# Gated delta attention, two expert layers and a gated mix layer

A Trainium2 kernel in Tile, and a series of changes to it. Each change is traced through the code, then its result is given.

The kernel updates an activation `xT` of 1024 tokens by 256 channels through four phases: `attention` over 16 heads, `experts64`, `gated_mix` and `experts8`. Before each later phase, `conditioned` multiplies the sigmoid of `xT` by a ratio that `ratio_piece` made from forward and backward scans and left in DRAM, and splits the product into high and low parts for TensorE. In `attention`, generator streams such as `decays`, `keys`, `prepare` and `invert` are interleaved over units of one head and one half, sharing PSUM banks and SBUF slots by tag. Tile derives waits from the recorded reads and writes of each tile, and grants a slot once the earlier tile in it has been released by all its accessors.

## The inputs

The reference program's inputs, by name, type and shape:

~~~text
x: float32 [4, 256, 256]
fside_BxSxS_0: float32 [4, 256, 256]
cond_512: float32 [4, 64]
L0_cond_w: float32 [256]
L0_cond_u: float32 [256]
L0_attn_w_qkv: float32 [256, 8192]
L0_attn_w_z: float32 [256, 4096]
L0_attn_w_b: float32 [256, 32]
L0_attn_w_a: float32 [256, 32]
L0_attn_conv_w: float32 [8192, 4]
L0_attn_dt_bias: float32 [32]
L0_attn_a_log: float32 [32]
L0_attn_norm_w: float32 [128]
L0_attn_w_out: float32 [4096, 256]
L0_cond2_w: float32 [256]
L0_cond2_u: float32 [256]
L0_ffn_gate_w: float32 [64, 256]
L0_ffn_gate_bias: float32 [64]
L0_ffn_w1: float32 [64, 64, 256]
L0_ffn_w2: float32 [64, 256, 64]
L0_ffn_shared_up: float32 [256, 256]
L0_ffn_shared_down: float32 [256, 256]
L1_cond_w: float32 [256]
L1_cond_u: float32 [256]
L1_attn_W_in: float32 [1024, 256]
L1_attn_conv_w: float32 [512, 512]
L1_attn_W_x: float32 [160, 512]
L1_attn_W_dt: float32 [512, 128]
L1_attn_b_dt: float32 [512]
L1_attn_D: float32 [512]
L1_attn_W_out: float32 [256, 512]
L1_cond2_w: float32 [256]
L1_cond2_u: float32 [256]
L1_ffn_w_router: float32 [256, 8]
L1_ffn_w_fc: float32 [8, 256, 256]
L1_ffn_w_proj: float32 [8, 256, 256]
~~~

## The kernel

This version passes the check below. Parts that the changes do not touch are left out, as marked.

~~~python
from contextlib import ExitStack
import numpy as np
import concourse.bass as bass
import concourse.tile as tile
from concourse import mybir
from concourse._compat import with_exitstack
F32 = mybir.dt.float32
F32R = mybir.dt.float32r
BF16 = mybir.dt.bfloat16
AF = mybir.ActivationFunctionType
ALU = mybir.AluOpType
AX = mybir.AxisListType
PSUM = bass.MemoryType.PSUM
DRAM = bass.MemoryType.DRAM
P = 128
B, T, C = 4, 256, 256
NTOK = B * T
NH = 16
BIG = 3.0e38
IDENT, LT, SL, MASK = range(4)
GROUP, HALVES = 2, 2
UNITS = GROUP * HALVES
PENDING = 9
VO, ACC, VN, TWICE = 2, 2, 1, ("wkq",)
OO, RE, ST, ZS = 2, 1, 1, 1
BANKS = {"keys": 1, "prepare": 2, "values": 1, "complete": 1, "finish": 2, "output": 1}
AHEAD = 7
KEPT, BACK, KQ = 3, 2, 2
KEPT_SHAPES = {"attn0": (P, 4, P), "attn1": (P, 4, P), "kq": (P, 2, 2, P), "k_tok": (P, 2, P)}
EARLY = 2
URGENT = None
def _constants():
    r = np.arange(P)[:, None]
    c = np.arange(P)[None, :]
    m = np.zeros((P, 4, P), np.float32)
    m[:, IDENT] = r == c
    m[:, LT] = r <= c
    m[:, SL] = r > c
    m[:, MASK] = np.where(r > c, -1.0e30, 0.0)
    return m
def _indicators():
    m = np.zeros((32, 4, P), np.float32)
    for p in range(4):
        m[3 + 3 * p : 6 + 3 * p, p] = -1.0
    return m.reshape(32, 4 * P)
def _lower8():
    g = np.arange(8)
    m = (g[None, :] < g[:, None]).astype(np.float32)
    return np.ascontiguousarray(np.broadcast_to(m[None], (P, 8, 8)))
def _rows(a, n=P):
    k = a.shape[0] // n
    return np.ascontiguousarray(a.reshape(k, n, *a.shape[1:]).swapaxes(0, 1))
def _all(a):
    return np.ascontiguousarray(np.broadcast_to(a[None], (P, *a.shape)))
def _lay_out(i):
# ... lines 56 to 94 left out
    return d
def _over(ap, axis, n):
    ap = ap.unsqueeze(axis)
    shape = list(ap.shape)
    shape[axis] = n
    return ap.to_broadcast(shape)
class Unit:
    def __init__(self, group, h, s, at, w):
        self.group, self.h, self.s, self.w = group, h, s, w
        self.tag = f"{h}_{s}"
        self.cols = slice(s * 512, s * 512 + 512)
        self.at = slice(at * 8, at * 8 + 8)
class Group:
    def __init__(self, g):
        self.tag = f"g{g}"
        self.units = []
        for h in range(g * GROUP, g * GROUP + GROUP):
            w = {}
            for s in range(HALVES):
                self.units.append(Unit(self, h, s, len(self.units), w))
class Program:
    def __init__(self, ctx, tc, t):
        self.ctx, self.tc, self.nc, self.t = ctx, tc, tc.nc, t
        nc = self.nc
        keep = self.keep = ctx.enter_context(tc.tile_pool(name="keep", bufs=1))
        def load(name, engine=None):
            src = t[name]
            to = keep.tile(list(src.shape), F32, name=f"sb_{name}", tag=name)
            (engine or nc.sync).dma_start(out=to, in_=src)
            return to
        self.cond = load("cond", nc.scalar)
        self.wu = load("wu", nc.scalar)
        self.xT = keep.tile([P, 2, NTOK], F32, name="sb_xT", tag="xT")
# ... lines 128 to 132 left out
        self.act = [
            keep.tile([P, 2, NTOK], F32R, name=f"act{n}", tag=f"act{n}") for n in ("hi", "lo")
        ]
        self.neghalf = keep.tile([P, 4], F32, name="neghalf", tag="neghalf")
        nc.vector.memset(self.neghalf, -0.5)
        self.dram = ctx.enter_context(tc.tile_pool(name="dram", bufs=1, space=DRAM))
        self.rpool = ctx.enter_context(tc.tile_pool(name="rpool", bufs=2))
        self.scr = ctx.enter_context(tc.tile_pool(name="scr", bufs=1))
        self.ratios = [
            self.dram.tile([P, 2, NTOK], F32, name=f"ratio{c}", tag=f"ratio{c}") for c in range(4)
        ]
    def split(self, x, hi, lo, first, second):
        if first is self.nc.scalar:
            first.copy(hi, x)
        else:
            first.tensor_scalar(hi, x, 1.0, 0.0, ALU.mult, ALU.add)
        second.tensor_tensor(lo, x, hi.bitcast(F32), ALU.subtract)
    def product(self, ps, pairs, start=True, stop=True):
        n = len(pairs)
        for k, ((ah, al), (bh, bl)) in enumerate(pairs):
            mm = self.nc.tensor.matmul
            mm(ps, ah, bh, start=start and k == 0, stop=False)
            mm(ps, ah, bl, start=False, stop=False)
            mm(ps, al, bh, start=False, stop=stop and k == n - 1)
    def const(self, at):
        return self.ident if at == IDENT else self.consts[:, at, :]
    def cond_scalars(self):
        nc, keep = self.nc, self.keep
        tf = keep.tile([P, B], F32, name="tf", tag="tf")
        nc.vector.tensor_reduce(tf, self.cond, AX.X, ALU.add)
        nc.scalar.activation(tf, tf, AF.Sigmoid)
        tfd = keep.tile([P, B], F32, name="tfd", tag="tfd")
        nc.vector.tensor_scalar(tfd, tf, 0.5, 0.5, ALU.mult, ALU.add)
        self.tfo = keep.tile([P, B], F32, name="tfo", tag="tfo")
        nc.vector.tensor_scalar(self.tfo, tf, 0.2, 0.8, ALU.mult, ALU.add)
        self.ntfo = keep.tile([P, B], F32, name="ntfo", tag="ntfo")
        nc.vector.tensor_scalar_mul(self.ntfo, self.tfo, -1.0)
        ew = keep.tile([P, 4, 2], F32, name="ew", tag="ew")
        nc.scalar.activation(ew, self.wu[:, :, 0, :], AF.Exp)
        nc.scalar.activation(ew, ew, AF.Exp, scale=-1.0)
        self.decay = keep.tile([P, 4, 2, B], F32, name="decay", tag="decay")
        nc.vector.tensor_tensor(
            self.decay, _over(ew, 3, B), tfd[:, None, None, :].to_broadcast([P, 4, 2, B]), ALU.mult
        )
    def both_ways(self, c, cc, b, E, F, G):
        nc = self.nc
        at = slice(b % 2 * T, b % 2 * T + T) if E.shape[2] > T else slice(0, T)
        decay = self.decay[:, c, cc, b : b + 1]
        for j in range(2):
            x, fw, bw = (a[:, j, at] for a in (E, F, G))
            every = decay.to_broadcast([P, T])
            nc.vector.tensor_tensor_scan(fw, every, x, 0.0, ALU.mult, ALU.add)
            nc.vector.tensor_tensor_scan(bw[:, ::-1], every, x[:, ::-1], 0.0, ALU.mult, ALU.add)
        fw, bw = F[:, :, at.start : at.stop - 1], G[:, :, at.start + 1 : at.stop]
        nc.vector.scalar_tensor_tensor(fw, bw, decay, fw, ALU.mult, ALU.add)
    def ratio_piece(self, c, cc, b):
        nc = self.nc
        cols = slice(b * T, b * T + T)
        def new(n, shape=(P, 2, T)):
            return self.scr.tile(list(shape), F32, name=f"{n}_{c}_{cc}_{b}", tag=n)
        f = self.rpool.tile([P, T], F32, name=f"f_{c}_{cc}_{b}", tag="f")
        nc.sync.dma_start(out=f, in_=self.t["fT"][:, cc, cols])
        E, X, F, G = (new(n) for n in ("rE", "rX", "rF", "rG"))
        nc.sync.dma_start(out=E, in_=self.ek[cc][:, :, cols])
        if c == 1:
            nc.sync.dma_start(out=X[:, 0], in_=self.euk[cc][:, cols])
        else:
            u = self.wu[:, c, 1, cc : cc + 1]
            nc.vector.tensor_scalar(X[:, 0], f, u, 30.0, ALU.add, ALU.min)
            nc.scalar.activation(X[:, 0], X[:, 0], AF.Exp)
        nc.gpsimd.tensor_tensor(X[:, 1], X[:, 0], f, ALU.mult)
        self.both_ways(c, cc, b, E, F, G)
        nc.gpsimd.tensor_tensor(F, F, X, ALU.add)
        den, num = F[:, 0], F[:, 1]
        nc.vector.tensor_scalar_max(den, den, 1e-8)
        nc.vector.reciprocal(den, den)
        nc.vector.scalar_tensor_tensor(
            num, num, self.tfo[:, b : b + 1], den, ALU.mult, ALU.mult
        )
        nc.sync.dma_start(out=self.ratios[c][:, cc, cols], in_=num)
    def ratio_pieces(self, c):
        return [(c, cc, b) for b in range(B) for cc in range(2)]
    def first_act(self):
        nc, scratch = self.nc, self.scratch
        self.ek = [self.dram.tile([P, 2, NTOK], F32, name=f"ek{k}", tag=f"ek{k}") for k in range(2)]
        self.euk = [self.dram.tile([P, NTOK], F32, name=f"euk{k}", tag=f"euk{k}") for k in range(2)]
# ... lines 219 to 225 left out
        def load_f(name, cc, s):
            f = scratch("back_kq", name, [P, 512], 2)
            nc.sync.dma_start(out=f, in_=self.t["fT"][:, cc, halves[s]])
            return f
        def exp_u(c, cc, f, x):
            nc.vector.tensor_scalar(x, f, self.wu[:, c, 1, cc : cc + 1], 30.0, ALU.add, ALU.min)
            nc.scalar.activation(x, x, AF.Exp)
        for s in range(2):
            for cc in range(2):
                name = f"{cc}{s}"
                f = load_f(f"f{name}", cc, s)
                E = scratch("o", f"E{name}", [P, 2, 512], OO)
                X, F, G = (scratch("R", f"{n}{name}", [P, 2, 512], PENDING) for n in "XFG")
# ... lines 239 to 242 left out
                for x in (E, X):
                    nc.gpsimd.tensor_tensor(x[:, 1], x[:, 0], f, ALU.mult)
                nc.sync.dma_start(out=self.ek[cc][:, :, halves[s]], in_=E)
                for b in (2 * s, 2 * s + 1):
# ... lines 247 to 271 left out
    def conditioned(self, c, pool):
        nc = self.nc
        self.actT = pool.tile([P, 2, NTOK], F32, name=f"actT{c}", tag="actT")
        for half in range(2):
            cols = slice(half * 512, half * 512 + 512)
            for cc in range(2):
                ratio = pool.tile([P, 512], F32, name=f"rat{c}_{half}{cc}", tag=f"rat{half}{cc}")
                nc.sync.dma_start(out=ratio, in_=self.ratios[c][:, cc, cols])
                to = self.actT[:, cc, cols]
                nc.scalar.activation(to, self.xT[:, cc, cols], AF.Sigmoid)
                nc.vector.tensor_tensor(to, to, ratio, ALU.mult)
                hi, lo = (a[:, cc, cols] for a in self.act)
                self.split(to, hi, lo, nc.scalar, nc.vector)
    def gates(self):
        nc, keep, scratch = self.nc, self.keep, self.scratch
        shape = [P, 2, 2, 32, 2]
        self.nbeta = keep.tile(shape, F32, name="nbeta", tag="nbeta")
        self.eG = keep.tile(shape, F32, name="eG", tag="eG")
        self.decE = keep.tile(shape, F32, name="decE", tag="decE")
        self.G = self.dram.tile([2, P, 3, P], BF16, name="G", tag="G")
        na = keep.tile([P, 32], F32, name="na", tag="na")
        nc.scalar.activation(na, self.dta[:, 1, :], AF.Exp)
        nc.vector.tensor_scalar_mul(na, na, -1.0)
        def flat(x):
            return x.rearrange("p n h b -> p (n h b)")
        for s in range(2):
# ... lines 298 to 338 left out
            )
            bank = scratch("finish", f"rows{s}", [P, 512], BANKS["finish"], self.psum)
            rows, fromstart, toend = (bank[:, k * P : k * P + P] for k in range(3))
            nc.tensor.matmul(rows, y, self.const(LT), start=True, stop=True)
            nc.tensor.matmul(fromstart, self.const(LT), y, start=True, stop=True)
            nc.tensor.matmul(toend, self.const(SL), y, start=True, stop=True)
            parts = scratch("U", f"G{s}", [P, 3, P], 1, dtype=BF16)
            left = e
# ... lines 347 to 351 left out
            nc.sync.dma_start(out=self.G[s], in_=parts)
            nc.scalar.activation(flat(self.eG[:, s]), fromstart, AF.Exp)
            nc.scalar.activation(flat(self.decE[:, s]), toend, AF.Exp)
            yield
    def decay_operands(self):
        nc, keep = self.nc, self.keep
        self.identb = keep.tile([P, P], BF16, name="identb", tag="identb")
        self.maskb = keep.tile([P, P], BF16, name="maskb", tag="maskb")
        nc.vector.tensor_copy(self.identb, self.const(IDENT))
        nc.vector.tensor_copy(self.maskb, self.const(MASK))
        self.gl = [keep.tile([P, P], BF16, name=f"gl{n}", tag=f"gl{n}") for n in range(4)]
        self.gr = [keep.tile([P, 512], BF16, name=f"gr{n}", tag=f"gr{n}") for n in range(4)]
        self.T64 = [keep.tile([P, 8, 64], F32, name=f"T64_{n}", tag=f"T64_{n}") for n in range(2)]
        indic = self.scratch("acc", "indic", [32, 512], ACC)
        nc.scalar.dma_start(out=indic, in_=self.t["indic"])
        self.ones = keep.tile([P, 1], F32, name="ones", tag="ones")
        nc.gpsimd.memset(self.ones, 1.0)
        for n in range(4):
            nc.gpsimd.memset(self.gl[n], 0.0)
            nc.gpsimd.memset(self.gl[n][:3, :], 1.0)
            nc.gpsimd.memset(self.gr[n], 0.0)
            nc.scalar.copy(self.gr[n][:32, :], indic)
        for n in range(2):
            nc.gpsimd.memset(self.T64[n][:64], 0.0)
    def attention(self, between):
        nc, tc = self.nc, self.tc
        with ExitStack() as es:
            self.psum = es.enter_context(tc.tile_pool(name="psum", bufs=1, space=PSUM))
            self.ap = es.enter_context(tc.tile_pool(name="ap", bufs=1))
            def load(name, to):
                nc.scalar.dma_start(out=to, in_=self.t[name])
                return to
# ... lines 384 to 386 left out
            self.ident = self.keep.tile([P, P], F32, name="ident", tag="ident")
            nc.gpsimd.tensor_copy(self.ident, self.consts[:, IDENT, :])
            first, gates = self.first_act(), self.gates()
            next(first)
            self.decay_operands()
            next(gates)
            next(first)
            next(gates)
            groups = [Group(g) for g in range(NH // GROUP)]
            units = [u for g in groups for u in g.units]
            self.kept = [
                [
                    {
                        name: self.dram.tile(list(shape), F32, name=f"{name}_{h}_{x}", tag=f"{name}_{h}_{x}")
# ... lines 401 to 406 left out
            def together(*streams):
                streams = list(streams)
                while streams:
                    streams = [x for x in streams if next(x, self) is not self]
            def prepared(n):
                if units[n].s == 0:
                    yield from self.urgent(self.decays(units[n : n + HALVES]))
                yield from self.prepare(units[n])
            together(self.decays(units[:4:2]), self.lead(units[0], "keys", "prepare"), self.lead(units[2], "values", "output"))
            next(first)
            together(self.decays(units[1:4:2]), self.lead(units[1], "keys", "prepare"), self.lead(units[3], "values", "output"))
            together(self.keys(units[UNITS]))
# ... lines 419 to 442 left out
    def scratch(self, tag, name, shape, bufs, pool=None, dtype=F32):
        return (pool or self.ap).tile(shape, dtype, name=f"{name}_first", tag=tag, bufs=bufs)
    def tile(self, u, shape, name, bufs=1, dtype=F32):
        return self.ap.tile(shape, dtype, name=f"{name}_{u.tag}", tag=name, bufs=bufs)
    def bank(self, u, use, shape=(P, 512)):
        return self.psum.tile(list(shape), F32, name=f"{use}_{u.tag}", tag=use, bufs=BANKS[use])
    def weights(self, u, *names):
        nc = self.nc
        if u.s:
            return
        for name in names:
            raw = self.tile(u, [P, 2, 256], "raw", bufs=2)
            nc.sync.dma_start(out=raw, in_=self.t[name][u.h])
            bufs = 2 if name in TWICE else 1
            u.w[name] = [
                self.tile(u, [P, 2, 256], name + n, bufs=bufs, dtype=F32R) for n in ("hi", "lo")
            ]
            self.split(raw, *u.w[name], nc.gpsimd, nc.gpsimd)
    def convolved(self, u, use, wT, at, ci):
        nc = self.nc
# ... lines 463 to 465 left out
        acc = self.tile(u, [P, 2, T], "acc", ACC)
# ... lines 467 to 477 left out
    def square(self, u, x, total):
        sq = self.tile(u, [P, P], "sq")
        self.nc.scalar.activation(sq, x, AF.Square, accum_out=total)
    def decays(self, units):
        nc = self.nc
        for u in units:
            u.decays = []
            for n in range(2):
                at = 2 * u.s + n
                gl, gr = self.gl[at], self.gr[at]
                rows = self.G[u.s, n * 64 + 4 * u.h : n * 64 + 4 * u.h + 4]
                nc.sync.dma_start(out=gl[3:15, :], in_=rows.rearrange("p k t -> (p k) t"))
                nc.sync.dma_start(
                    out=gr[:3, :].rearrange("k (p t) -> k p t", p=4),
                    in_=rows.rearrange("p k t -> k p t"),
                )
                ps = self.bank(u, "prepare", (P, 4, P))
                nc.tensor.matmul(ps, self.identb, _over(self.maskb, 1, 4), start=True, stop=False)
                flat = ps.rearrange("p q d -> p (q d)")
                nc.tensor.matmul(flat, gl, gr, start=False, stop=True)
                u.decays.append(self.tile(u, [P, 4, P], f"attn{n}", KEPT))
                nc.scalar.activation(u.decays[n], ps, AF.Exp)
        yield
    def lead(self, u, keys, prepare):
        yield from self.keys(u, keys)
        yield from self.prepare(u, prepare)
    def keys(self, u, use="keys"):
        nc, h = self.nc, u.h
        self.weights(u, "wkq")
        u.kq = [self.tile(u, [P, 2, 2, P], f"kq{n}", KQ) for n in range(2)]
        for j, first in enumerate((NH, 0)):
            acc = self.convolved(u, use, u.w["wkq"], j, first + h)
            for n in range(2):
                nc.scalar.activation(u.kq[n][:, :, j, :], acc[:, :, n * P : n * P + P], AF.Silu)
            yield
        nc.sync.dma_start(out=self.kept[u.s][h]["kq"], in_=u.kq[1])
    def prepare(self, u, use="prepare"):
# ... lines 515 to 517 left out
        def new(*args, **kw):
            return self.tile(u, *args, **kw)
        if u is u.group.units[0]:
            u.group.Rd = self.tile(u.group, [P, 32, 32], "Rd")
# ... lines 522 to 524 left out
        for b in range(2):
            nc.tensor.transpose(sums[:, b * P : b * P + P], kq[0][:, b, 0, :], ident)
        nc.scalar.copy(k_tok, sums[:, : 2 * P].rearrange("p (b d) -> p b d", b=2))
        nc.sync.dma_start(out=self.kept[s][h]["k_tok"], in_=k_tok)
        ss = sums[:, 2 * P : 2 * P + 8].rearrange("p (n b j) -> p n b j", n=2, b=2)
        for n in range(2):
            sq = new([P, 2, 2, P], "sq")
            nc.scalar.activation(sq, kq[n], AF.Square)
            for b in range(2):
                for j in range(2):
                    nc.tensor.matmul(
                        ss[:, n, b, j : j + 1], sq[:, b, j, :], self.ones, start=True, stop=True
                    )
        yield
# ... lines 539 to 542 left out
        u.qeps = new([P, 2, 2, 2], "qeps", PENDING + 1)
        nc.gpsimd.tensor_copy(u.qeps, _over(q2, 2, 2))
        nc.vector.reciprocal(n2, k2)
        nc.gpsimd.tensor_tensor(n1, k2, self.neghalf.rearrange("p (n b) -> p n b", n=2), ALU.pow)
        u.minus = new([P, 2, 2], "minus", PENDING + 1)
        nc.vector.scalar_tensor_tensor(u.minus, k2, -1.0, n1, ALU.mult, ALU.mult)
        c1 = new([P, 2, 2, 2], "c1", 2)
        nc.gpsimd.tensor_tensor(c1, _over(n2, 2, 2), self.nbeta[:, s, :, heads, :], ALU.mult)
        u.cE = new([P, 2, 2], "cE", PENDING + 1)
        nc.gpsimd.tensor_tensor(u.cE, c1[:, 0], self.decE[:, s, 0, heads, :], ALU.mult)
        u.eG = self.eG[:, s, 1, heads, :]
        yield
        u.R = new([P, 8, P], "R", PENDING)
        attn = u.decays
        for n in range(2):
            at = attn[n]
            c = c1[:, n].rearrange("p v b -> p (v b)")
            nc.gpsimd.tensor_tensor(at, at, _over(c, 2, P), ALU.mult)
        yield
        for n in range(2):
            ps = self.bank(u, use)
            for b in range(2):
                nc.tensor.matmul(
                    ps[:, b * 256 : b * 256 + 256],
                    kq[n][:, b, 0, :],
                    kq[n][:, b].rearrange("p j d -> p (j d)"),
                    start=True,
                    stop=True,
                )
            psv = ps.rearrange("p (b j d) -> p b j d", b=2, j=2)
            at = attn[n].rearrange("p (v b) d -> p v b d", v=2)
            r = u.R[:, 4 * n : 4 * n + 4].rearrange("p (v b) d -> p v b d", v=2)
            nc.vector.tensor_tensor(r, _over(psv[:, :, 0, :], 1, 2), at, ALU.mult)
            nc.vector.tensor_tensor(at, _over(psv[:, :, 1, :], 1, 2), at, ALU.mult)
            nc.sync.dma_start(out=self.kept[s][h][f"attn{n}"], in_=attn[n])
            yield
# ... lines 579 to 582 left out
    def urgent(self, steps):
        while True:
            with self.tc.high_priority(URGENT):
                if next(steps, self) is self:
                    return
            yield
    def invert(self, g):
        nc = self.nc
        def new(name, shape=(P, 32, 32), bufs=1, tag=None):
            name, tag = f"{name}_{g.tag}", tag or name
            return self.ap.tile(list(shape), F32, name=name, tag=tag, bufs=bufs)
        R = new("Rt")
        nc.vector.transpose(R, g.Rd.rearrange("p a i -> p i a"))
        Y = new("Y")
        nc.gpsimd.memset(Y, 0.0)
        nc.gpsimd.memset(Y.rearrange("p i c -> p (i c)")[:, ::33], 1.0)
        yield
        for m in range(31):
            shape = [P, 31 - m, m + 1]
            size = shape[1] * shape[2]
            tmp = new("tmp", (P, 256))[:, :size].rearrange("p (i c) -> p i c", c=m + 1)
            below = Y[:, m + 1 :, : m + 1]
            nc.vector.tensor_tensor(
                tmp,
                R[:, m + 1 :, m : m + 1].to_broadcast(shape),
                Y[:, m : m + 1, : m + 1].to_broadcast(shape),
                ALU.mult,
            )
            nc.vector.tensor_tensor(below, below, tmp, ALU.add)
            if m % 3 == 2:
                yield
        g.T32, g.X32 = new("T32"), new("X32")
# ... lines 615 to 621 left out
    def values(self, u):
        nc, h = self.nc, u.h
        self.weights(u, "wv")
        vo = u.vo = [self.tile(u, [P, 2, 2, P], f"vo{n}", VO) for n in range(2)]
        for v in range(2):
# ... lines 627 to 630 left out
            for n in range(2):
                for b in range(2):
                    at = (2 * n + b) * P
                    nc.tensor.transpose(
                        ps[:, at : at + P], acc[:, b, n * P : n * P + P], self.const(IDENT)
                    )
# ... lines 637 to 642 left out
    def complete(self, u):
        nc, h, s, g = self.nc, u.h, u.s, u.group
        ident = self.const(IDENT)
        def new(*args, **kw):
            return self.tile(u, *args, **kw)
        def lv():
            return self.bank(u, "complete", (P, 4, P))
# ... lines 650 to 655 left out
        for q in range(2):
            at = slice(32 * q, 32 * q + 32)
            nc.sync.dma_start(out=T64[at, :, at], in_=T32[at])
        def small(lo, size):
            return lv().rearrange("p a d -> p (a d)")[lo : lo + size, : 8 * size].rearrange(
                "p (a d) -> p a d", a=8
            )
        def blocks(out, lhsT, rhs):
            for a in range(8):
                nc.tensor.matmul(out[:, a, :], lhsT[:, a, :], rhs[:, a, :], start=True, stop=True)
        U = new([P, 8, 32], "U")
# ... lines 667 to 692 left out
    def finish(self, u):
        nc, h, s = self.nc, u.h, u.s
        ident = self.const(IDENT)
        def new(*args, **kw):
            return self.tile(u, *args, **kw)
        def lv():
            return self.bank(u, "finish", (P, 4, P))
        X, vo = u.R, u.vo
        o = u.o = new([P, 2, 2, 2, P], "o", OO)
        def problems(lhsT, rhs):
            ps = lv()
            for p in range(4):
                nc.tensor.matmul(ps[:, p, :], lhsT(p), rhs[:, p, :], start=True, stop=True)
            return ps
        def vob(x):
            return x.rearrange("p v b d -> p (v b) d")
        def vb(x):
            return x.rearrange("p (v b) d -> p v b d", v=2)
        def norm(n):
            rs = new([P, 4], "rs", 2)
            on = vob(o[:, n])
            for p in range(4):
                self.square(u, on[:, p, :], rs[:, p : p + 1])
            qeps = u.qeps[:, n].rearrange("p v b -> p (v b)")
            nc.vector.scalar_tensor_tensor(rs, rs, 1.0 / P, qeps, ALU.mult, ALU.add)
            nc.gpsimd.tensor_tensor(rs, rs, self.neghalf, ALU.pow)
            nc.gpsimd.tensor_tensor(on, on, _over(rs, 2, P), ALU.mult)
# ... lines 720 to 742 left out
        def with_state(j):
            ps = lv()
            flat = ps.rearrange("p q d -> p (q d)")
            for b in range(2):
                nc.tensor.matmul(
                    flat[:, b * 256 : b * 256 + 256],
                    u.back["kq"][:, b, j, :],
                    state[:, b].rearrange("p v d -> p (v d)"),
                    start=True,
                    stop=True,
                )
            return ps.rearrange("p (b v) d -> p v b d", b=2)
# ... lines 755 to 780 left out
    def output(self, u):
        nc = self.nc
        self.weights(u, "wz")
        if not u.s:
            u.w["wo"] = self.tile(u, [P, 2, 256], "wo")
            nc.sync.dma_start(out=u.w["wo"], in_=self.t["wo"][u.h])
        zs = self.tile(u, [P, 2, 512], "zs", ZS)
# ... lines 788 to 801 left out
        for cc in range(2):
# ... lines 803 to 810 left out
            yield
    def linear(self, ps, wT, at, rhs, cols, start=True, stop=True):
        pairs = [
            ([x[:, k, at * P : at * P + P] for x in wT], [x[:, k, cols] for x in rhs])
            for k in range(rhs[0].shape[1])
        ]
        self.product(ps, pairs, start, stop)
    def ranks(self, pool, x, lower8):
        nc = self.nc
        gt = pool.tile([P, 8, 8, 8], F32, name="rk_gt", tag="rk_gt")
        eq = pool.tile([P, 8, 8, 8], F32, name="rk_eq", tag="rk_eq")
        rank = pool.tile([P, 8, 8], F32, name="rk", tag="rk")
        other, own = _over(x, 2, 8), _over(x, 3, 8)
        nc.vector.tensor_tensor(gt, other, own, ALU.is_gt)
        nc.vector.tensor_tensor(eq, other, own, ALU.is_equal)
        nc.vector.tensor_tensor(eq, eq, _over(lower8, 1, 8), ALU.mult)
        nc.vector.tensor_tensor(gt, gt, eq, ALU.add)
        nc.vector.tensor_reduce(rank, gt, AX.X, ALU.add)
        return rank
    def logits(self, pool, w, n):
        ps = pool.tile([P, 512], F32, name="logits", tag="tr")
        for t in range(8):
            for k in range(2):
                self.nc.tensor.matmul(
                    ps[:, t * n : t * n + n],
                    self.actT[:, k, t * P : t * P + P],
                    w[:, k, :],
                    start=k == 0,
                    stop=k == 1,
                )
        return ps[:, : 8 * n].rearrange("p (t e) -> p t e", e=n)
    def by_expert(self, psp, pool, w, n):
        nc = self.nc
        wT = pool.tile([n, NTOK], F32, name="wT", tag="wT")
        for half in range(2):
            ps = psp.tile([P, 512], F32, name=f"wT_ps{half}", tag="tr")
            for t in range(4):
                nc.tensor.transpose(
                    ps[:n, t * P : t * P + P], w[:, half * 4 + t, :], self.const(IDENT)
                )
            nc.scalar.copy(wT[:, half * 512 : half * 512 + 512], ps[:n, :])
        return wT
    def add_to_x(self, acc):
        for (cc, half), ps in acc.items():
            to = self.xT[:, cc, half * 512 : half * 512 + 512]
            self.nc.vector.tensor_tensor(to, to, ps, ALU.add)
    def weighted_square(self, pool, ps, wb, name):
        nc = self.nc
        hw = pool.tile([P, 512], F32, name=f"hw_{name}", tag="hw")
        if wb is None:
            nc.scalar.activation(hw, ps, AF.Relu)
        else:
            nc.vector.scalar_tensor_tensor(hw, ps, 0.0, wb, ALU.max, ALU.mult)
        nc.vector.scalar_tensor_tensor(hw, ps, 0.0, hw, ALU.max, ALU.mult)
        parts = [pool.tile([P, 512], F32R, name=f"hw{n}_{name}", tag=f"hw{n}") for n in ("hi", "lo")]
        self.split(hw, *parts, nc.scalar, nc.gpsimd)
        return parts
    def parts(self, pool, x, name, first, second, **kw):
        shape = list(x.shape)
        hl = [pool.tile(shape, F32R, name=f"{name}{n}", tag=f"{kw.get('tag', name)}{n}") for n in ("hi", "lo")]
        self.split(x, *hl, first, second)
        return hl
    def down(self, acc, hw, w, **kw):
        for cc in range(2):
            at = slice(cc * P, cc * P + P)
            self.product(acc[cc], [([x[:, at] for x in w], hw)], **kw)
    def rows_out(self, wT, n, name):
        rows = self.nc.dram_tensor(name, (n, NTOK), F32, kind="Internal").ap()
        self.nc.sync.dma_start(out=rows, in_=wT)
        return rows
    def experts64(self, between):
        nc, tc, t = self.nc, self.tc, self.t
        with ExitStack() as es:
            fp = es.enter_context(tc.tile_pool(name="fp", bufs=1))
            self.conditioned(1, fp)
            wp = es.enter_context(tc.tile_pool(name="fw", bufs=3))
            hp = es.enter_context(tc.tile_pool(name="fh", bufs=4))
            accp = es.enter_context(tc.tile_pool(name="facc", bufs=1, space=PSUM))
            psp = es.enter_context(tc.tile_pool(name="fps", bufs=2, space=PSUM))
            def load(name):
                to = fp.tile(list(t[name].shape), F32, name=f"sb_{name}", tag=name)
                nc.sync.dma_start(out=to, in_=t[name])
                return to
            gateT, gateb, lower8 = load("gateT"), load("gateb"), load("lower8")
            supT = self.parts(fp, load("supT"), "sup", nc.gpsimd, nc.gpsimd)
            sdnT = self.parts(fp, load("sdnT"), "sdn", nc.gpsimd, nc.gpsimd)
            def new(name, shape=(P, 8, 64)):
                return fp.tile(list(shape), F32, name=name, tag=name)
            scores, sb, srt, top = new("scores"), new("sb"), new("srt"), new("top", (P, 8, 8))
            nc.scalar.activation(scores, self.logits(psp, gateT, 64), AF.Sigmoid)
            nc.vector.tensor_tensor(sb, scores, _over(gateb, 1, 8), ALU.add)
            for b in range(8):
                for g in range(8):
                    at = slice(g * 8, g * 8 + 8)
                    nc.vector.max(out=srt[:, b, at], in_=sb[:, b, at])
            by8 = srt.rearrange("p t (g e) -> p t g e", e=8)
            gs, gm = new("gs", (P, 8, 8)), new("gm", (P, 8, 8))
            nc.vector.tensor_tensor(gs, by8[:, :, :, 0], by8[:, :, :, 1], ALU.add)
            rank = self.ranks(fp, gs, lower8)
            nc.vector.tensor_scalar(gm, rank, 3.5, None, ALU.is_lt)
            nc.vector.tensor_scalar(gs, gm, BIG, BIG, ALU.mult, ALU.subtract)
            sbg = sb.rearrange("p t (g e) -> p t g e", e=8)
            nc.vector.tensor_tensor(sbg, sbg, _over(gm, 3, 8), ALU.mult)
            nc.vector.tensor_tensor(sbg, sbg, _over(gs, 3, 8), ALU.add)
            for b in range(8):
                nc.vector.max(out=top[:, b, :], in_=sb[:, b, :])
# ... lines 917 to 933 left out
            acc = {
                (cc, half): accp.tile([P, 512], F32, name=f"acc{cc}{half}", tag=f"acc{cc}{half}")
# ... lines 936 to 939 left out
            for m in range(2):
                for half, cols in enumerate(halves):
                    ps = psp.tile([P, 512], F32, name=f"hs{m}{half}", tag="h")
                    self.linear(ps, supT, m, self.act, cols)
                    hw = self.weighted_square(hp, ps, None, f"s{m}{half}")
                    to = [acc[cc, half] for cc in range(2)]
                    self.down(to, hw, [x[:, m, :] for x in sdnT], start=m == 0, stop=False)
            for q in range(8):
                w12 = wp.tile([P, 4, 2, C], F32, name=f"w12_{q}", tag="w12")
                nc.sync.dma_start(out=w12, in_=t["w12"][q])
                for j in range(4):
                    pair = 4 * q + j
                    wj = self.parts(wp, w12[:, j], f"w{pair}", nc.gpsimd, nc.vector, tag="wj")
                    w1 = [x[:, 0, :].rearrange("p (k m) -> p k m", k=2) for x in wj]
                    wb = hp.tile([P, NTOK], F32, name=f"wb{pair}", tag="wb")
                    for e in range(2):
                        nc.sync.dma_start(
                            out=wb[e * 64 : e * 64 + 64, :],
                            in_=rows[2 * pair + e : 2 * pair + e + 1, :].to_broadcast([64, NTOK]),
                        )
                    for half, cols in enumerate(halves):
                        name = f"{pair}{half}"
                        ps = psp.tile([P, 512], F32, name=f"h{name}", tag="h")
                        self.linear(ps, w1, 0, self.act, cols)
                        hw = self.weighted_square(hp, ps, wb[:, cols], name)
                        to = [acc[cc, half] for cc in range(2)]
                        self.down(to, hw, [x[:, 1, :] for x in wj], start=False, stop=pair == 31)
                    for f in between.get(pair, ()):
                        f()
            self.add_to_x(acc)
    def gated_mix(self):
        nc, tc, t = self.nc, self.tc, self.t
        with ExitStack() as es:
            wp = es.enter_context(tc.tile_pool(name="gm", bufs=1))
            self.conditioned(2, wp)
            psp = es.enter_context(tc.tile_pool(name="gmps", bufs=4, space=PSUM))
            def load(name):
                to = wp.tile(list(t[name].shape), F32, name=f"sb_{name}", tag=name)
                nc.sync.dma_start(out=to, in_=t[name])
                return to
            winT, mixT, woutT = (
                self.parts(wp, load(n), n, nc.gpsimd, nc.vector) for n in ("winT", "mixT", "woutT")
            )
            dskip = load("dskip")
            xi = [wp.tile([P, 4, NTOK], F32R, name=f"xi{n}", tag=f"xi{n}") for n in ("hi", "lo")]
            y = [wp.tile([P, 4, 512], F32R, name=f"y{n}", tag=f"y{n}") for n in ("hi", "lo")]
            zs = wp.tile([P, 4, NTOK], F32, name="zsl1", tag="zsl1")
            halves = [slice(0, 512), slice(512, 1024)]
            for m in range(8):
                for half, cols in enumerate(halves):
                    ps = psp.tile([P, 512], F32, name=f"in{m}{half}", tag="ps")
                    self.linear(ps, winT, m, self.act, cols)
                    if m < 4:
                        self.split(ps, *(x[:, m, cols] for x in xi), nc.scalar, nc.vector)
                    else:
                        nc.scalar.activation(zs[:, m - 4, cols], ps, AF.Silu)
            for half, cols in enumerate(halves):
                for m in range(4):
                    ps = psp.tile([P, 512], F32, name=f"mix{m}{half}", tag="ps")
                    self.linear(ps, mixT, m, xi, cols)
                    z = zs[:, m, cols]
                    nc.vector.scalar_tensor_tensor(
                        z, ps, dskip[:, m : m + 1], z, ALU.mult, ALU.mult
                    )
                    self.split(z, *(x[:, m, :] for x in y), nc.scalar, nc.gpsimd)
                for cc in range(2):
                    ps = psp.tile([P, 512], F32, name=f"out{cc}{half}", tag="ps")
                    self.linear(ps, woutT, cc, y, slice(0, 512))
                    self.add_to_x({(cc, half): ps})
    def experts8(self):
        nc, tc, t = self.nc, self.tc, self.t
        with ExitStack() as es:
            fp = es.enter_context(tc.tile_pool(name="ep", bufs=1))
            self.conditioned(3, fp)
            wp = es.enter_context(tc.tile_pool(name="ew", bufs=3))
            hp = es.enter_context(tc.tile_pool(name="eh", bufs=4))
            accp = es.enter_context(tc.tile_pool(name="eacc", bufs=1, space=PSUM))
            psp = es.enter_context(tc.tile_pool(name="eps", bufs=2, space=PSUM))
            router = fp.tile([P, 2, 8], F32, name="sb_router", tag="router")
            nc.sync.dma_start(out=router, in_=t["router"])
            lower8 = fp.tile([P, 8, 8], F32, name="lower8", tag="lower8")
            nc.sync.dma_start(out=lower8, in_=t["lower8"])
            lg = fp.tile([P, 8, 8], F32, name="lg", tag="lg")
            nc.vector.tensor_copy(lg, self.logits(psp, router, 8))
            rank = self.ranks(fp, lg, lower8)
            nc.vector.tensor_scalar(rank, rank, 1.5, None, ALU.is_lt)
            m8 = fp.tile([P, 8], F32, name="m8", tag="m8")
            nc.vector.tensor_reduce(m8, lg, AX.X, ALU.max)
            nc.vector.tensor_tensor(lg, lg, _over(m8, 2, 8), ALU.subtract)
            nc.scalar.activation(lg, lg, AF.Exp)
            nc.vector.tensor_tensor(lg, lg, rank, ALU.mult)
            nc.vector.tensor_reduce(m8, lg, AX.X, ALU.add)
            nc.vector.reciprocal(m8, m8)
            nc.vector.tensor_tensor(lg, lg, _over(m8, 2, 8), ALU.mult)
            rows = self.rows_out(self.by_expert(psp, fp, lg, 8), 8, "rows8")
            acc = {
                (cc, half): accp.tile([P, 512], F32, name=f"eacc{cc}{half}", tag=f"acc{cc}{half}")
                for cc in range(2)
                for half in range(2)
            }
            for e in range(8):
                w = wp.tile([P, 2, 2, C], F32, name=f"fcpj{e}", tag="fcpj")
                nc.sync.dma_start(out=w, in_=t["fcpj"][e])
                we = self.parts(wp, w, f"fcpj{e}", nc.gpsimd, nc.vector, tag="we")
                wb = hp.tile([P, NTOK], F32, name=f"ewb{e}", tag="wb")
                nc.sync.dma_start(out=wb, in_=rows[e : e + 1, :].to_broadcast([P, NTOK]))
                for half in range(2):
                    cols = slice(half * 512, half * 512 + 512)
                    for m in range(2):
                        name = f"e{e}{half}{m}"
                        ps = psp.tile([P, 512], F32, name=f"h{name}", tag="h")
                        self.linear(ps, [x[:, 0] for x in we], m, self.act, cols)
                        hw = self.weighted_square(hp, ps, wb[:, cols], name)
                        self.down(
                            [acc[cc, half] for cc in range(2)],
                            hw,
                            [x[:, 1, m, :] for x in we],
                            start=e == 0 and m == 0,
                            stop=e == 7 and m == 1,
                        )
            self.add_to_x(acc)
    def spread(self, c, at, step):
        out = {}
        for n, piece in enumerate(self.ratio_pieces(c)):
            out.setdefault(at + n * step, []).append(lambda p=piece: self.ratio_piece(*p))
        return out
@with_exitstack
def program(ctx: ExitStack, tc: tile.TileContext, t, out):
    p = Program(ctx, tc, t)
    p.attention(p.spread(1, 22, 1))
    p.experts64({**p.spread(2, 0, 4), **p.spread(3, 2, 4)})
    p.gated_mix()
    p.experts8()
    tc.nc.sync.dma_start(out=out, in_=p.xT)
def kernel(**inputs):
# ... lines 1075 to 1078 left out
    t = {
        k: nc.dram_tensor(f"in_{k}", a.shape, mybir.dt.from_np(a.dtype), kind="ExternalInput").ap()
        for k, a in arrays.items()
    }
    out = nc.dram_tensor("out_x", (P, 2, NTOK), F32, kind="ExternalOutput").ap()
# ... lines 1084 to 1089 left out
~~~

## The check

Each version is built for the chip and then run in the instruction-level simulator with its race detector on. The run must end, and the outputs must be finite and agree with the reference within bounds. A version can fail by a data race (a PSUM bank conflict among them), a semaphore race, a deadlock, NaN or inf, wrong values, a read of memory that it has not written, or a refusal by the build. The simulator fills memory that was never written with NaN and refuses most reads of bytes that still belong to an earlier tile. Tile gives a tile its slot at its first write; tiles of one tag take their slots in the order in which the code first writes them, while other ready work may be reordered; a deadlock over slots is found when the kernel is built.

## Change 1, to the kernel above

~~~diff
--- before.py
+++ after.py
@@ -28,6 +28,7 @@
 KEPT, BACK, KQ = 3, 2, 2
 KEPT_SHAPES = {"attn0": (P, 4, P), "attn1": (P, 4, P), "kq": (P, 2, 2, P), "k_tok": (P, 2, P)}
 EARLY = 2
+SPLIT = 4
 URGENT = None
 def _constants():
     r = np.arange(P)[:, None]
@@ -179,12 +180,13 @@
         at = slice(b % 2 * T, b % 2 * T + T) if E.shape[2] > T else slice(0, T)
         decay = self.decay[:, c, cc, b : b + 1]
         for j in range(2):
-            x, fw, bw = (a[:, j, at] for a in (E, F, G))
+            x, fw = E[:, j, at], F[:, j, at]
+            bw = G if len(G.shape) == 2 else G[:, j, at]
             every = decay.to_broadcast([P, T])
             nc.vector.tensor_tensor_scan(fw, every, x, 0.0, ALU.mult, ALU.add)
             nc.vector.tensor_tensor_scan(bw[:, ::-1], every, x[:, ::-1], 0.0, ALU.mult, ALU.add)
-        fw, bw = F[:, :, at.start : at.stop - 1], G[:, :, at.start + 1 : at.stop]
-        nc.vector.scalar_tensor_tensor(fw, bw, decay, fw, ALU.mult, ALU.add)
+            fw = fw[:, : T - 1]
+            nc.vector.scalar_tensor_tensor(fw, bw[:, 1:], decay, fw, ALU.mult, ALU.add)
     def ratio_piece(self, c, cc, b):
         nc = self.nc
         cols = slice(b * T, b * T + T)
@@ -192,8 +194,10 @@
             return self.scr.tile(list(shape), F32, name=f"{n}_{c}_{cc}_{b}", tag=n)
         f = self.rpool.tile([P, T], F32, name=f"f_{c}_{cc}_{b}", tag="f")
         nc.sync.dma_start(out=f, in_=self.t["fT"][:, cc, cols])
-        E, X, F, G = (new(n) for n in ("rE", "rX", "rF", "rG"))
+        E, F, G = new("rE"), new("rF"), new("rG", (P, T))
         nc.sync.dma_start(out=E, in_=self.ek[cc][:, :, cols])
+        self.both_ways(c, cc, b, E, F, G)
+        X = E
         if c == 1:
             nc.sync.dma_start(out=X[:, 0], in_=self.euk[cc][:, cols])
         else:
@@ -201,7 +205,6 @@
             nc.vector.tensor_scalar(X[:, 0], f, u, 30.0, ALU.add, ALU.min)
             nc.scalar.activation(X[:, 0], X[:, 0], AF.Exp)
         nc.gpsimd.tensor_tensor(X[:, 1], X[:, 0], f, ALU.mult)
-        self.both_ways(c, cc, b, E, F, G)
         nc.gpsimd.tensor_tensor(F, F, X, ALU.add)
         den, num = F[:, 0], F[:, 1]
         nc.vector.tensor_scalar_max(den, den, 1e-8)
@@ -376,8 +379,8 @@
     def attention(self, between):
         nc, tc = self.nc, self.tc
         with ExitStack() as es:
-            self.psum = es.enter_context(tc.tile_pool(name="psum", bufs=1, space=PSUM))
-            self.ap = es.enter_context(tc.tile_pool(name="ap", bufs=1))
+            self.psum = es.enter_context(tc.tile_pool(name="psum", bufs=1, space=PSUM, reuse_waits="tile"))
+            self.ap = es.enter_context(tc.tile_pool(name="ap", bufs=1, reuse_waits="tile"))
             def load(name, to):
                 nc.scalar.dma_start(out=to, in_=self.t[name])
                 return to
@@ -970,9 +973,9 @@
     def gated_mix(self):
         nc, tc, t = self.nc, self.tc, self.t
         with ExitStack() as es:
-            wp = es.enter_context(tc.tile_pool(name="gm", bufs=1))
+            wp = es.enter_context(tc.tile_pool(name="gm", bufs=1, reuse_waits="tile"))
             self.conditioned(2, wp)
-            psp = es.enter_context(tc.tile_pool(name="gmps", bufs=4, space=PSUM))
+            psp = es.enter_context(tc.tile_pool(name="gmps", bufs=4, space=PSUM, reuse_waits="tile"))
             def load(name):
                 to = wp.tile(list(t[name].shape), F32, name=f"sb_{name}", tag=name)
                 nc.sync.dma_start(out=to, in_=t[name])
@@ -1009,12 +1012,12 @@
     def experts8(self):
         nc, tc, t = self.nc, self.tc, self.t
         with ExitStack() as es:
-            fp = es.enter_context(tc.tile_pool(name="ep", bufs=1))
+            fp = es.enter_context(tc.tile_pool(name="ep", bufs=1, reuse_waits="tile"))
             self.conditioned(3, fp)
-            wp = es.enter_context(tc.tile_pool(name="ew", bufs=3))
-            hp = es.enter_context(tc.tile_pool(name="eh", bufs=4))
-            accp = es.enter_context(tc.tile_pool(name="eacc", bufs=1, space=PSUM))
-            psp = es.enter_context(tc.tile_pool(name="eps", bufs=2, space=PSUM))
+            wp = es.enter_context(tc.tile_pool(name="ew", bufs=3, reuse_waits="tile"))
+            hp = es.enter_context(tc.tile_pool(name="eh", bufs=4, reuse_waits="tile"))
+            accp = es.enter_context(tc.tile_pool(name="eacc", bufs=1, space=PSUM, reuse_waits="tile"))
+            psp = es.enter_context(tc.tile_pool(name="eps", bufs=2, space=PSUM, reuse_waits="tile"))
             router = fp.tile([P, 2, 8], F32, name="sb_router", tag="router")
             nc.sync.dma_start(out=router, in_=t["router"])
             lower8 = fp.tile([P, 8, 8], F32, name="lower8", tag="lower8")
~~~

The change moves `both_ways` ahead of the making of `X`, aliases `X` to `E`, gives `rG` one [P, T] half used for both `j`, and sets `reuse_waits="tile"` on several pools. Two things are to be checked: whether every scan of `E` has read it before `X` is written there, and whether each combine in `both_ways` reads the `bw` of its own `j`.

In `ratio_piece` the DMA from `self.ek[cc]` fills `E`, and `self.both_ways(c, cc, b, E, F, G)` stands ahead of `X = E`. That call issues four scans on VectorE, two per `j`, which read `E[:, 0]` and `E[:, 1]`. The next writes are the `euk` DMA or the `tensor_scalar` and Exp into `X[:, 0]`, then the GpSimd multiply into `X[:, 1]`. Both names are one tile with one access history, so each of these writes waits for the scans before it. Afterwards the Exp, the multiply and the add `F, F, X` read the tile, and all of them need the new contents.

`rG` is [P, T], so `len(G.shape) == 2` hands all 256 columns to each `j`. The combine now stands inside the loop: the backward scan fills `bw`, `bw[:, 1:]` times `decay` is added into `fw[:, : T - 1]`, and only then does `j = 1` overwrite `bw`. The Trainium skill's page "VectorE: DVE Perf Modes" says the DVE drain does not make a same-engine read after write safe; Tile's recorded dependencies supply that wait and the one before the overwrite. Each combine reads its own `bw`. `reuse_waits="tile"` changes no tile and no access, and Tile still supplies all waits.

Verdict: it passes the check.

Result: the version passed the check.

## Change 2, on top of change 1

~~~diff
--- before.py
+++ after.py
@@ -495,9 +495,8 @@
                     in_=rows.rearrange("p k t -> k p t"),
                 )
                 ps = self.bank(u, "prepare", (P, 4, P))
-                nc.tensor.matmul(ps, self.identb, _over(self.maskb, 1, 4), start=True, stop=False)
                 flat = ps.rearrange("p q d -> p (q d)")
-                nc.tensor.matmul(flat, gl, gr, start=False, stop=True)
+                nc.tensor.matmul(flat, gl, gr, start=True, stop=True)
                 u.decays.append(self.tile(u, [P, 4, P], f"attn{n}", KEPT))
                 nc.scalar.activation(u.decays[n], ps, AF.Exp)
         yield
@@ -561,6 +560,7 @@
             at = attn[n]
             c = c1[:, n].rearrange("p v b -> p (v b)")
             nc.gpsimd.tensor_tensor(at, at, _over(c, 2, P), ALU.mult)
+            nc.gpsimd.affine_select(at, at, [[0, 4], [1, P]], ALU.is_ge, 0.0, base=0, channel_multiplier=-1)
         yield
         for n in range(2):
             ps = self.bank(u, use)
@@ -601,17 +601,20 @@
         nc.gpsimd.memset(Y.rearrange("p i c -> p (i c)")[:, ::33], 1.0)
         yield
         for m in range(31):
-            shape = [P, 31 - m, m + 1]
-            size = shape[1] * shape[2]
-            tmp = new("tmp", (P, 256))[:, :size].rearrange("p (i c) -> p i c", c=m + 1)
-            below = Y[:, m + 1 :, : m + 1]
-            nc.vector.tensor_tensor(
-                tmp,
-                R[:, m + 1 :, m : m + 1].to_broadcast(shape),
-                Y[:, m : m + 1, : m + 1].to_broadcast(shape),
-                ALU.mult,
-            )
-            nc.vector.tensor_tensor(below, below, tmp, ALU.add)
+            for engine, first, past, name in ((nc.vector, 0, min(m + 1, SPLIT), "tmp"), (nc.gpsimd, SPLIT, m + 1, "tmpp")):
+                if past <= first:
+                    continue
+                shape = [P, 31 - m, past - first]
+                size = shape[1] * shape[2]
+                tmp = new(name, (P, 256))[:, :size].rearrange("p (i c) -> p i c", c=shape[2])
+                below = Y[:, m + 1 :, first:past]
+                engine.tensor_tensor(
+                    tmp,
+                    R[:, m + 1 :, m : m + 1].to_broadcast(shape),
+                    Y[:, m : m + 1, first:past].to_broadcast(shape),
+                    ALU.mult,
+                )
+                engine.tensor_tensor(below, below, tmp, ALU.add)
             if m % 3 == 2:
                 yield
         g.T32, g.X32 = new("T32"), new("X32")
@@ -884,12 +887,12 @@
     def experts64(self, between):
         nc, tc, t = self.nc, self.tc, self.t
         with ExitStack() as es:
-            fp = es.enter_context(tc.tile_pool(name="fp", bufs=1))
+            fp = es.enter_context(tc.tile_pool(name="fp", bufs=1, reuse_waits="tile"))
             self.conditioned(1, fp)
-            wp = es.enter_context(tc.tile_pool(name="fw", bufs=3))
-            hp = es.enter_context(tc.tile_pool(name="fh", bufs=4))
-            accp = es.enter_context(tc.tile_pool(name="facc", bufs=1, space=PSUM))
-            psp = es.enter_context(tc.tile_pool(name="fps", bufs=2, space=PSUM))
+            wp = es.enter_context(tc.tile_pool(name="fw", bufs=3, reuse_waits="tile"))
+            hp = es.enter_context(tc.tile_pool(name="fh", bufs=4, reuse_waits="tile"))
+            accp = es.enter_context(tc.tile_pool(name="facc", bufs=1, space=PSUM, reuse_waits="tile"))
+            psp = es.enter_context(tc.tile_pool(name="fps", bufs=2, space=PSUM, reuse_waits="tile"))
             def load(name):
                 to = fp.tile(list(t[name].shape), F32, name=f"sb_{name}", tag=name)
                 nc.sync.dma_start(out=to, in_=t[name])
@@ -973,9 +976,9 @@
     def gated_mix(self):
         nc, tc, t = self.nc, self.tc, self.t
         with ExitStack() as es:
-            wp = es.enter_context(tc.tile_pool(name="gm", bufs=1, reuse_waits="tile"))
+            wp = es.enter_context(tc.tile_pool(name="gm", bufs=1))
             self.conditioned(2, wp)
-            psp = es.enter_context(tc.tile_pool(name="gmps", bufs=4, space=PSUM, reuse_waits="tile"))
+            psp = es.enter_context(tc.tile_pool(name="gmps", bufs=4, space=PSUM))
             def load(name):
                 to = wp.tile(list(t[name].shape), F32, name=f"sb_{name}", tag=name)
                 nc.sync.dma_start(out=to, in_=t[name])
@@ -1012,12 +1015,12 @@
     def experts8(self):
         nc, tc, t = self.nc, self.tc, self.t
         with ExitStack() as es:
-            fp = es.enter_context(tc.tile_pool(name="ep", bufs=1, reuse_waits="tile"))
+            fp = es.enter_context(tc.tile_pool(name="ep", bufs=1))
             self.conditioned(3, fp)
-            wp = es.enter_context(tc.tile_pool(name="ew", bufs=3, reuse_waits="tile"))
-            hp = es.enter_context(tc.tile_pool(name="eh", bufs=4, reuse_waits="tile"))
-            accp = es.enter_context(tc.tile_pool(name="eacc", bufs=1, space=PSUM, reuse_waits="tile"))
-            psp = es.enter_context(tc.tile_pool(name="eps", bufs=2, space=PSUM, reuse_waits="tile"))
+            wp = es.enter_context(tc.tile_pool(name="ew", bufs=3))
+            hp = es.enter_context(tc.tile_pool(name="eh", bufs=4))
+            accp = es.enter_context(tc.tile_pool(name="eacc", bufs=1, space=PSUM))
+            psp = es.enter_context(tc.tile_pool(name="eps", bufs=2, space=PSUM))
             router = fp.tile([P, 2, 8], F32, name="sb_router", tag="router")
             nc.sync.dma_start(out=router, in_=t["router"])
             lower8 = fp.tile([P, 8, 8], F32, name="lower8", tag="lower8")
~~~

The change replaces the mask matmul with an `affine_select` after the exponential, splits the column updates in `invert` between two engines, and moves `reuse_waits="tile"` from the last two phases to `experts64`. Two things are to be checked: whether `affine_select` leaves in `at` what the mask gave, whatever the unmasked `AF.Exp` yields, and whether both engines read finished row `m` of `Y`.

`decay_operands` sets `gl[:3]` to ones, and the indicator rows put -1.0 in `gr`, so `nc.tensor.matmul(flat, gl, gr, start=True, stop=True)` leaves G(c) - G(r) in each block, G being a running sum of negative log decays. For r <= c this is a decay's logarithm. For r > c the sign flips, and up to 127 steps add up to a positive exponent that no line bounds now that -1.0e30 is absent. fp32 Exp overflows above about 88.7, a mean of 0.7 per step over 127 steps. `nc.scalar.activation(u.decays[n], ps, AF.Exp)` therefore writes inf, for any sum past that, from the `prepare` bank into an `attn` tile, a full stage before `affine_select` runs in `prepare`.

In `invert`, trip `m` gives VectorE columns 0 to min(m + 1, 4) and GpSimd columns 4 to m + 1. A column `c` below m of row `m` was last written in trip m - 1 by the engine that owns `c`, and column m holds the 1 of the memset, so both engines read a finished row.

The inf is met at the Exp, before any inversion. The select runs only later, and the check fails a version for inf from this Exp.

Verdict: it produces NaN or inf.

Result: the version produced NaN or inf.

~~~text
NonfiniteError: dt.float32@prepare_0_0_534_set:[[512, 128], [1, 512]]_acted has 6400 nonfinite elements, 9.765625%
~~~

## Change 3, to the kernel above

~~~diff
--- before.py
+++ after.py
@@ -492,9 +492,8 @@
                     in_=rows.rearrange("p k t -> k p t"),
                 )
                 ps = self.bank(u, "prepare", (P, 4, P))
-                nc.tensor.matmul(ps, self.identb, _over(self.maskb, 1, 4), start=True, stop=False)
                 flat = ps.rearrange("p q d -> p (q d)")
-                nc.tensor.matmul(flat, gl, gr, start=False, stop=True)
+                nc.tensor.matmul(flat, gl, gr, start=True, stop=True)
                 u.decays.append(self.tile(u, [P, 4, P], f"attn{n}", KEPT))
                 nc.scalar.activation(u.decays[n], ps, AF.Exp)
         yield
@@ -558,6 +557,7 @@
             at = attn[n]
             c = c1[:, n].rearrange("p v b -> p (v b)")
             nc.gpsimd.tensor_tensor(at, at, _over(c, 2, P), ALU.mult)
+            nc.gpsimd.affine_select(at, at, [[0, 4], [1, P]], ALU.is_ge, 0.0, base=0, channel_multiplier=-1)
         yield
         for n in range(2):
             ps = self.bank(u, use)
~~~

The change drops the mask matmul from `decays`, making the remaining matmul a whole accumulation group, and adds an `affine_select` to `prepare` after the multiplication by `c`. Two things are to be checked: whether the select's kept region equals the unmasked region of `MASK` in each of the four blocks, and whether any unmasked `AF.Exp` result, infinite ones included, is replaced before `attn0` or `attn1` is used.

`m[:, MASK] = np.where(r > c, -1.0e30, 0.0)` leaves r <= c open, and `_over(self.maskb, 1, 4)` laid it over four blocks. The select's value is column minus partition, because `[[0, 4], [1, P]]` steps 0 over blocks and 1 over columns and `channel_multiplier=-1` subtracts the partition. `ALU.is_ge` keeps c >= r and fills 0.0 elsewhere. The two regions agree in every block.

Rows 0 to 2 of `gl` are ones and rows 3 to 14 hold G; `gr` holds G and, in block p, -1.0. The lone matmul thus gives G(c) - G(r), with G a running sum of negative log decays. Below the diagonal that is the sum of up to 127 log-decay magnitudes with a positive sign, so Exp returns the reciprocal of a decay product. It passes 3.4e38 once the sum exceeds about 88.7. `nc.scalar.activation(u.decays[n], ps, AF.Exp)` reads the whole `prepare` bank in `decays` and stores inf in an `attn` tile for any such sum; the multiplication by `c` comes next, and the select only after that.

The select could replace these entries only later. The check does not allow inf from this Exp, and it is already written.

Verdict: it produces NaN or inf.

Result: the version produced NaN or inf.

~~~text
NonfiniteError: dt.float32@prepare_0_0_526_set:[[512, 128], [1, 512]]_acted has 6400 nonfinite elements, 9.765625%
~~~

## Change 4, on top of change 1

This one passes the check and is taken as given; later changes start from it.

~~~diff
--- before.py
+++ after.py
@@ -601,17 +601,20 @@
         nc.gpsimd.memset(Y.rearrange("p i c -> p (i c)")[:, ::33], 1.0)
         yield
         for m in range(31):
-            shape = [P, 31 - m, m + 1]
-            size = shape[1] * shape[2]
-            tmp = new("tmp", (P, 256))[:, :size].rearrange("p (i c) -> p i c", c=m + 1)
-            below = Y[:, m + 1 :, : m + 1]
-            nc.vector.tensor_tensor(
-                tmp,
-                R[:, m + 1 :, m : m + 1].to_broadcast(shape),
-                Y[:, m : m + 1, : m + 1].to_broadcast(shape),
-                ALU.mult,
-            )
-            nc.vector.tensor_tensor(below, below, tmp, ALU.add)
+            for engine, first, past, name in ((nc.vector, 0, min(m + 1, SPLIT), "tmp"), (nc.gpsimd, SPLIT, m + 1, "tmpp")):
+                if past <= first:
+                    continue
+                shape = [P, 31 - m, past - first]
+                size = shape[1] * shape[2]
+                tmp = new(name, (P, 256))[:, :size].rearrange("p (i c) -> p i c", c=shape[2])
+                below = Y[:, m + 1 :, first:past]
+                engine.tensor_tensor(
+                    tmp,
+                    R[:, m + 1 :, m : m + 1].to_broadcast(shape),
+                    Y[:, m : m + 1, first:past].to_broadcast(shape),
+                    ALU.mult,
+                )
+                engine.tensor_tensor(below, below, tmp, ALU.add)
             if m % 3 == 2:
                 yield
         g.T32, g.X32 = new("T32"), new("X32")
@@ -884,12 +887,12 @@
     def experts64(self, between):
         nc, tc, t = self.nc, self.tc, self.t
         with ExitStack() as es:
-            fp = es.enter_context(tc.tile_pool(name="fp", bufs=1))
+            fp = es.enter_context(tc.tile_pool(name="fp", bufs=1, reuse_waits="tile"))
             self.conditioned(1, fp)
-            wp = es.enter_context(tc.tile_pool(name="fw", bufs=3))
-            hp = es.enter_context(tc.tile_pool(name="fh", bufs=4))
-            accp = es.enter_context(tc.tile_pool(name="facc", bufs=1, space=PSUM))
-            psp = es.enter_context(tc.tile_pool(name="fps", bufs=2, space=PSUM))
+            wp = es.enter_context(tc.tile_pool(name="fw", bufs=3, reuse_waits="tile"))
+            hp = es.enter_context(tc.tile_pool(name="fh", bufs=4, reuse_waits="tile"))
+            accp = es.enter_context(tc.tile_pool(name="facc", bufs=1, space=PSUM, reuse_waits="tile"))
+            psp = es.enter_context(tc.tile_pool(name="fps", bufs=2, space=PSUM, reuse_waits="tile"))
             def load(name):
                 to = fp.tile(list(t[name].shape), F32, name=f"sb_{name}", tag=name)
                 nc.sync.dma_start(out=to, in_=t[name])
~~~

## Change 5, on top of change 4

~~~diff
--- before.py
+++ after.py
@@ -205,6 +205,7 @@
             nc.vector.tensor_scalar(X[:, 0], f, u, 30.0, ALU.add, ALU.min)
             nc.scalar.activation(X[:, 0], X[:, 0], AF.Exp)
         nc.gpsimd.tensor_tensor(X[:, 1], X[:, 0], f, ALU.mult)
+        self.both_ways(c, cc, b, E, F, G)
         nc.gpsimd.tensor_tensor(F, F, X, ALU.add)
         den, num = F[:, 0], F[:, 1]
         nc.vector.tensor_scalar_max(den, den, 1e-8)
~~~

The change adds a second `both_ways` call to `ratio_piece`, after `X` is made and before `F` and `X` are added, keeping the earlier call. Two things are to be checked: whether `E`, which `X` aliases, holds the values from `self.ek` when the second call's scans read it, and whether each write of `rG` waits for the preceding reads of that buffer.

`X = E` makes the two names one tile. After the first `both_ways`, `X[:, 0]` receives the `euk` DMA for `c == 1`, or Exp of `f` plus `u` clipped at 30 for the other layers, and GpSimd writes `X[:, 0]` times `f` into `X[:, 1]`. Both halves of the `self.ek` data are then gone. The added call scans `E[:, j, at]`, which now holds `X`, and each forward scan starts from 0.0 and overwrites all 256 columns of `F[:, j]`. The sums from `self.ek`, which carries no layer index, are lost; `F` holds sums of terms weighted with this layer's `u`, to which `X` is added again.

`rG` is written by a backward scan and read by the combine of the same `j`, now four times per piece, all on VectorE. Tile orders each overwrite behind the preceding combine, so there is no race.

The fault is in the values. `num` over `den` goes to `self.ratios[c]` in 8 pieces for each of layers 1, 2 and 3; `conditioned` multiplies it into the activations, and `add_to_x` carries it into `xT`, which is stored to `out`. The output is finite and wrong.

Verdict: it gives wrong values.

Result: the version gave wrong values.

~~~text
output 0 (4, 256, 256): relative error 6.535e-01 (under 2e-2 is asked for); farthest at (2, 51, 205): -37.70306396484375 for 68.39498138427734
~~~
